# A change to a kernel

A Trainium2 kernel in raw Bass. Each change is traced through the code before it is run; then its result is given, and at the end why.

## The inputs

The reference program's inputs, by name, type and shape:

~~~text
L0_attn_x: float32 [4, 512, 128]
L0_attn_W_q: float32 [128, 128]
L0_attn_b_q: float32 [128]
L0_attn_W_k: float32 [128, 128]
L0_attn_b_k: float32 [128]
L0_attn_W_v: float32 [128, 128]
L0_attn_b_v: float32 [128]
L0_attn_W_o: float32 [128, 128]
L0_attn_b_o: float32 [128]
L0_ffn_ln1_g: float32 [128]
L0_ffn_ln1_b: float32 [128]
L0_ffn_ln2_g: float32 [128]
L0_ffn_ln2_b: float32 [128]
L0_ffn_wq: float32 [128, 128]
L0_ffn_bq: float32 [128]
L0_ffn_wk: float32 [128, 128]
L0_ffn_bk: float32 [128]
L0_ffn_wv: float32 [128, 128]
L0_ffn_bv: float32 [128]
L0_ffn_wo: float32 [128, 128]
L0_ffn_bo: float32 [128]
L0_ffn_gate_w: float32 [128, 8]
L0_ffn_gate_b: float32 [8]
L0_ffn_w1: float32 [8, 128, 512]
L0_ffn_b1: float32 [8, 512]
L0_ffn_w2: float32 [8, 512, 128]
L0_ffn_b2: float32 [8, 128]
L1_attn_w_in: float32 [384, 128]
L1_attn_b_in: float32 [384]
L1_attn_w_out: float32 [128, 128]
L1_attn_b_out: float32 [128]
L1_ffn_wi_w: float32 [512, 128]
L1_ffn_wo_w: float32 [128, 512]
L1_ffn_lora_As: float32 [8, 16, 128]
L1_ffn_lora_Bs: float32 [8, 512, 16]
L1_ffn_top_k_indices: int32 [2]
L1_ffn_top_k_values: float32 [2]
~~~

## The kernel

This version passes the check below. Parts that the changes do not touch are left out, as marked.

~~~python
from contextlib import ExitStack
import concourse.bass as bass
from concourse import mybir
F32 = mybir.dt.float32
BF16 = mybir.dt.bfloat16
I32 = mybir.dt.int32
ALU = mybir.AluOpType
ACT = mybir.ActivationFunctionType
AX = mybir.AxisListType.X
P = 128
NB, S = 4, 512
TB = S // P
H, DH = 16, 8
E, F = 8, 512
FB = F // P
TOPK = 2
RANK = 16
EPS = 1e-5
SCALE = float(1.0 / DH ** 0.5)
MASKED = -1e30
NPROD = 6
KROWS = NPROD * DH
MROWS = 3
QPART = [0, 0, 0, 1, 1, 2]
KPART = [0, 1, 2, 0, 1, 0]
UNITS = 8
LEAD = 3
NPT = 8
PLAN = {
    (0, 0): ["stats+"], (0, 1): ["norm+"], (0, 2): ["hT+"], (0, 3): ["q+"],
    (1, 1): ["m1"], (1, 2): ["k+"], (1, 3): ["v+"],
    (3, 1): ["m2"], (3, 3): ["o0"],
    (5, 1): ["m3"], (5, 3): ["o1"],
    (7, 1): ["m0+"], (7, 3): ["o2"],
}
HEADJOBS = ["stats", "norm", "hT", "q", "k", "v"]
TAIL = ["o3", "onT", "out"]
NOBANK = ("stats", "norm")
def bank_jobs():
    order = []
    for u in range(UNITS):
        for k in range(4):
            order += [j for j in PLAN.get((u, k), []) if j.rstrip("+") not in NOBANK]
    return order + TAIL
BANK = bank_jobs()
BANKHEAD = ["hT", "q", "k", "v", "m0"]
def program(nc, d):
    with ExitStack() as ctx:
        def sb(name, shape, dt=F32):
            return ctx.enter_context(nc.sbuf_tensor(name, shape, dt))
        def sem(name):
            return ctx.enter_context(nc.semaphore(name))
        ps = ctx.enter_context(nc.psum_tensor("ps", [P, 8, 512], F32))
        SH = 7
        shared = ps[:, SH, :]
        shared_t = shared.rearrange("p (i c) -> p i c", c=P)
        pv_bank = ps[:, 6, :]
        NT = TB * (NB + 1)
        x = sb("x", [P, NT, P])
# ... lines 60 to 62 left out
        mv = sb("mv", [P, TB, 2])
        rstd = sb("rstd", [P, TB])
        rstd2 = sb("rstd2", [P, TB])
        lntmp = sb("lntmp", [P, TB])
        minus_half = sb("minus_half", [P, TB])
        hT = sb("hT", [P, S])
        q32 = sb("q32", [P, 2, S])
        rem = sb("rem", [P, 2, S])
        parts = sb("parts", [P, 2, 3, S], BF16)
        qs = [sb(f"qs{i}", [P, H // 2, S], BF16) for i in range(2)]
        ks = [sb(f"ks{i}", [P, H // 2, S], BF16) for i in range(2)]
        va = [sb(f"va{i}", [P, TB, H, 32]) for i in range(2)]
        negm = sb("negm", [P, 2, 2, 2, TB])
        mrem = sb("mrem", [P, 2, 2, TB])
        mpart = sb("mpart", [P, 2, 3, 2 * TB], BF16)
        mrow = sb("mrow", [2 * 3 * 2 * TB, P], BF16)
        pt = sb("pt", [P, NPT, 1024])
        ot = sb("ot", [P, S])
        rc = sb("rc", [P, TB, 4])
        on = sb("on", [P, TB, P])
# ... lines 83 to 96 left out
        bvb = sb("bvb", [P, 3, P])
        bob = sb("bob", [P, 3, P])
        gcol = sb("gcol", [P, 4])
        w1 = sb("w1", [P, E, F])
        w2 = sb("w2", [P, E, FB, P])
        b1c = sb("b1c", [P, E, FB])
        b2r = sb("b2r", [E, P])
        gw = sb("gw", [P, E])
        gbb = sb("gbb", [P, E])
        hTa = sb("hTa", [P, NB, S])
        logit = sb("logit", [P, TB, E])
        lmax = sb("lmax", [P, TB])
        pref_i = sb("pref_i", [P, TB, E], I32)
        pref = sb("pref", [P, TB, E])
        score = sb("score", [P, TB, E])
        smax = sb("smax", [P, TB])
        oneh = sb("oneh", [P, TB, E])
        ohT = sb("ohT", [E, NB, S])
        ohTb = sb("ohTb", [E, NB, S], BF16)
        pick = sb("pick", [E, E, P], BF16)
        ohs = sb("ohs", [E, S])
        relu = pt[:, 0, :].rearrange("p (a c) -> p a c", a=2)
        fold = pt[:, 1, :].rearrange("p (a c) -> p a c", a=2)
        mid = pt[:, 2:4, :].rearrange("p a (b c) -> p (a b) c", b=2)
        wi_raw = pt[:, 4, 0:F].rearrange("p (a c) -> p a c", c=P)
        wo_raw = pt[:, 4, F:2 * F]
        loA = pt[0:RANK, 5, 0:TOPK * P].rearrange("p (a c) -> p a c", a=TOPK)
        loB = pt[:, 5, F:F + TOPK * FB * RANK].rearrange("p (a b c) -> p a b c", a=TOPK, b=FB)
        loBT = pt[0:RANK, 6, :].rearrange("p (a c) -> p a c", a=TOPK)
        wiT = pt[:, 7, 0:F]
        wk = sb("wk", [P, TOPK, F])
        wo2 = sb("wo2", [P, FB, P])
        idx = sb("idx", [1, TOPK], I32)
        tkv = sb("tkv", [P, TOPK])
# ... lines 131 to 133 left out
        lora_loaded = sem("lora_loaded")
        const_done = sem("const_done")
        set_dve = sem("set_dve")
        set_pe = sem("set_pe")
# ... lines 138 to 146 left out
        qk_loaded = [sem("qk_loaded0"), sem("qk_loaded1")]
# ... lines 148 to 150 left out
        m_loaded = sem("m_loaded")
# ... lines 152 to 172 left out
        W = [
# ... lines 174 to 180 left out
        ORDER = [("attn", 0), ("moe", None), ("attn", 1), ("attn", 0), ("moe", None), ("ffn", None),
                 ("attn", 2), ("ffn", None)]
        ATTN_LN, ATTN_BANK = NB + 1, len(BANKHEAD) + NB * len(BANK)
        ATTN_HALVES, ATTN_QUADS = NB * UNITS + LEAD, NB * 4 + 1
        SETUP_BANK = 3 + 2 * TOPK
        ONE = 1
# ... lines 187 to 218 left out
        def tiles(t, b):
            return t[:, bass.ds(b * TB, TB), :] if not isinstance(b, int) else t[:, b * TB:(b + 1) * TB, :]
        def tile(t, b, j):
            return t[:, b * TB + j, :]
        def wait(eng, s, n):
            if not isinstance(n, int) or n > 0:
                eng.wait_ge(s, n)
        def apart(eng, s, n):
            wait(eng, s, n)
            if not isinstance(n, int):
                eng.sem_inc(stood_apart, 1)
        block = ctx.enter_context(nc.Block())
        def ln_stats(v, b, n, src, x_ready):
            if x_ready is not None:
                v.wait_ge(x_done, x_ready)
            wait(v, ln_x, n)
            for j in range(TB):
                v.bn_stats(stats[:, j, :], tile(src, b, j)).then_inc(ln_stat, 1)
            apart(v, ln_stat, n * 8 + 4)
            for j in range(TB):
                v.bn_aggr(mv[:, j, :], stats[:, j, :]).then_inc(ln_stat, 1)
        def ln_pool(g, n, twice):
            def step(i):
                return n * 7 + i
# ... lines 243 to 260 left out
        def ln_norm(v, b, n, bank_n, src, keep):
            v.wait_ge(ln_rstd, n * 7 + 7)
            if bank_n is not None:
                wait(v, bank_full, bank_n)
            if keep:
                for j in range(TB):
                    v.tensor_scalar(tile(res, b, j), tile(src, b, j), mv[:, j, 0:1], rstd[:, j:j + 1],
                                    ALU.subtract, ALU.mult).then_inc(h_kept, 1)
            for j in range(TB):
                ins = v.tensor_scalar(lnx[:, j, :], tile(src, b, j), mv[:, j, 0:1], rstd2[:, j:j + 1],
                                      ALU.subtract, ALU.mult)
            ins.then_inc(ln_x, 1)
        def transpose_ln(pe, n, bank_n):
            pe.wait_ge(ln_x, n + 1)
            wait(pe, bank_free, bank_n)
            for j in range(TB):
                ins = pe.transpose(shared_t[:, j, :], lnx[:, j, :], identf[:, :])
            ins.then_inc(bank_full, 1)
        def numbers(cnt, b, par):
            return dict(b=b, par=par, ln=b + cnt["ln"], half=b * UNITS + cnt["half"], quad=b * 4 + cnt["quad"],
                        unit=b * UNITS + cnt["attn"] * NB * UNITS, prep=b + cnt["prep"],
                        x_ready=b + (cnt["xd"] - NB + 1) if cnt["xd"] else None, ot=b * 4 + (cnt["attn"] * NB * 4 + ONE),
                        kept=b * TB + cnt["kept"],
                        xd=b + cnt["xd"])
        def bank_number(cnt, job, b):
            return b * len(BANK) + (cnt["bank"] + len(BANKHEAD) + BANK.index(job))
        def pass1_tile(pe, w, N, g, hf, r):
            s, i = r // TB, r % TB
            n = (N["half"] + 2 * g + hf) * 8 + r
            t, lo = 2 * g + hf, 64 * s
            q, k = qs[N["par"]], ks[N["par"]]
            width = (i + 1) * P if w["causal"] else S
            wait(pe, max_done, n - 1)
            ins = pe.matmul(ps[:, r % 2, 0:width], q[lo:lo + KROWS, t, i * P:(i + 1) * P],
                            k[lo:lo + KROWS, t, 0:width], start=True, stop=not w["causal"])
            if w["causal"]:
                ins = pe.matmul(ps[:, r % 2, i * P:width], identb[:, :], mask_q[:, :], start=False, stop=True)
            ins.then_inc(p1_ready, 1)
        def rowmax_tile(v, w, N, g, hf, r):
            s, i = r // TB, r % TB
            n = (N["half"] + 2 * g + hf) * 8 + r
            width = (i + 1) * P if w["causal"] else S
            v.wait_ge(p1_ready, n + 1)
            v.tensor_reduce(negm[:, g % 2, s, hf, i:i + 1], ps[:, r % 2, 0:width], AX, ALU.max,
                            negate=True).then_inc(max_done, 1)
        def split_max(g_, N, g, bank_n):
            n = (N["quad"] + g) * 4
            apart(g_, max_done, (N["half"] + 2 * g + 2) * 8)
            apart(g_, m_parts, n)
# ... lines 310 to 312 left out
            apart(g_, m_parts, n + 1)
            g_.tensor_tensor(rem_, src, mpart[:, :, 0, :], ALU.subtract).then_inc(m_parts, 1)
            apart(g_, m_parts, n + 2)
            g_.tensor_copy(mpart[:, :, 1, :], rem_).then_inc(m_parts, 1)
            apart(g_, m_parts, n + 3)
            g_.tensor_tensor(mpart[:, :, 2, :], rem_, mpart[:, :, 1, :], ALU.subtract).then_inc(m_parts, 1)
        def store_max(g_, N, g, bank_n):
            apart(g_, bank_free, bank_n + 1)
            for s in range(2):
                g_.dma_start(qs[N["par"]][64 * s + KROWS:64 * s + KROWS + MROWS, 2 * g:2 * g + 2, :],
                             mrow[24 * s:24 * s + 24, :]).then_inc(m_loaded, 16)
        def slot_cols(w, hf, kb):
            q0 = kb * P if w["causal"] else 0
            if w["causal"]:
                at = {0: 0, 1: S, 2: 0, 3: S - 2 * P}[kb]
            else:
                at = (kb % 2) * S
            return at, at + S - q0, q0
        def slot_width(w, hf):
            return slot_cols(w, hf, 2 * hf + 1)[1]
        def pass2_slot(pe, w, N, u, k):
            g, hf = u // 2, u % 2
            t, lo = 2 * g + k // 2, 64 * (k % 2)
            n = (N["unit"] + u) * 4 + k
            q, kk = qs[N["par"]], ks[N["par"]]
            flat = ps[:, 2 + 2 * (k % 2):4 + 2 * (k % 2), :].rearrange("p a c -> p (a c)")
            if k == 0 and hf == 0:
                pe.wait_ge(m_loaded, (N["quad"] + g + 1) * 32)
            wait(pe, exp_done, (n - 1 if u or k else n) + ONE)
            rows = KROWS + MROWS
            for kb in (2 * hf, 2 * hf + 1):
                a, z, q0 = slot_cols(w, hf, kb)
                ins = pe.matmul(flat[:, a:z], kk[lo:lo + rows, t, kb * P:(kb + 1) * P], q[lo:lo + rows, t, q0:S],
                                start=True, stop=not w["causal"])
                if w["causal"]:
                    ins = pe.matmul(flat[:, a:a + P], identb[:, :], mask_k[:, :], start=False, stop=True)
            ins.then_inc(p2_ready, 1)
        def exp_slot(a, w, N, u, k):
            n = (N["unit"] + u) * 4 + k
            flat = ps[:, 2 + 2 * (k % 2):4 + 2 * (k % 2), :].rearrange("p a c -> p (a c)")
            width = slot_width(w, u % 2)
            a.wait_ge(p2_ready, n + 1)
            if k == 0:
                wait(a, pv_done, N["unit"] + max(u - 1, 0) + ONE)
            a.activation(pt[:, (u % 2) * 4 + k, 0:width], flat[:, 0:width], ACT.Exp).then_inc(exp_done, 1)
        def pv_blocks(pe, w, N, u, second):
            g, hf = u // 2, u % 2
            kb = 2 * hf + second
            a, z, q0 = slot_cols(w, hf, kb)
            if not second:
                pe.wait_ge(exp_done, (N["unit"] + u + 1) * 4 + ONE)
                if hf == 0:
                    wait(pe, ot_ready, N["ot"] + g)
            for j in range(4):
                ins = pe.matmul(pv_bank[32 * j:32 * j + 32, q0:S], va[N["par"]][:, kb, 4 * g + j, :],
                                pt[:, hf * 4 + j, a:z], start=(kb == 0), stop=(kb == TB - 1))
            if second:
                ins.then_inc(pv_done, 1)
        def pe_job(pe, w, cnt, N, job, bn):
            if job == "hT":
                transpose_ln(pe, N["ln"], bn)
            elif job in ("q", "k"):
                wait(pe, bank_free, bn)
                pe.matmul(shared, w["wq" if job == "q" else "wk"], hT[:, :], start=True, stop=True).then_inc(bank_full, 1)
            elif job == "v":
                wait(pe, bank_free, bn)
                for i in range(TB):
                    ins = pe.matmul(shared_t[:, i, :], hT[:, i * P:(i + 1) * P], w["wv"], start=True, stop=True)
                ins.then_inc(bank_full, 1)
            elif job[0] == "m":
                g = int(job[1])
                pe.wait_ge(m_parts, (N["quad"] + g) * 4 + 4)
                apart(pe, bank_free, bn)
                pe.transpose(shared[0:48, 0:P // 2].bitcast(BF16), mpart[:, :, :, :].rearrange("p s r c -> p (s r c)"),
                             identb[:, :]).then_inc(bank_full, 1)
            elif job in ("o0", "o1", "o2", "o3"):
                pe.wait_ge(ot_ready, N["ot"] + int(job[1]) + 1)
                wait(pe, bank_free, bn)
                for i in range(TB):
                    ins = pe.transpose(shared_t[:, i, :], ot[:, i * P:(i + 1) * P], identf[:, :])
                ins.then_inc(bank_full, 1)
            elif job == "onT":
                wait(pe, bank_free, bn)
                for i in range(TB):
                    ins = pe.transpose(shared_t[:, i, :], on[:, i, :], identf[:, :])
                ins.then_inc(bank_full, 1)
            elif job == "out":
                wait(pe, bank_free, bn)
                for i in range(TB):
                    ins = pe.matmul(shared_t[:, i, :], onT[:, i * P:(i + 1) * P], w["wo"], start=True, stop=True)
                ins.then_inc(bank_full, 1)
        def act_job(a, w, cnt, N, job, bn):
# ... lines 405 to 407 left out
            elif job in ("q", "k"):
                c_ = 0 if job == "q" else 1
                col = 2 * w["n"] + c_
                a.wait_ge(bank_full, bn + 1)
                wait(a, split_done, (N["prep"] - 1) * 6 + 3 * c_ + 3)
                a.activation(q32[:, c_, :], shared, ACT.Identity, bias=bcols[:, col:col + 1],
                             scale=SCALE if job == "q" else 1.0).then_inc(bank_free, 1)
                a.wait_ge(bank_free, bn + 1)
                for hv in range(2):
                    wait(a, qk_loaded[hv], N["prep"] * (4 * NPROD * 16))
                a.activation(parts[:, c_, 0, :], q32[:, c_, :], ACT.Copy).then_inc(hi_done, 1)
            elif job[0] == "m":
                a.wait_ge(bank_full, bn + 1)
                wait(a, m_loaded, (N["quad"] + int(job[1])) * 32)
                a.activation(mrow[:, :], shared[0:48, 0:P // 2].bitcast(BF16), ACT.Copy).then_inc(bank_free, 1)
            elif job == "onT":
                a.wait_ge(bank_full, bn + 1)
                a.activation(onT[:, :], shared, ACT.Copy).then_inc(bank_free, 1)
        def ot_copy(a, N, u):
            g = u // 2
            a.wait_ge(pv_done, N["unit"] + u + 1 + ONE)
            a.activation(ot[:, :], pv_bank, ACT.Copy).then_inc(ot_ready, 1)
        def dve_job(v, w, cnt, N, job, bn):
# ... lines 431 to 434 left out
            elif job == "v":
                v.wait_ge(bank_full, bn + 1)
                v.tensor_tensor(va[N["par"]][:, :, :, 0:DH],
                                shared_t.rearrange("p i (h e) -> p i h e", e=DH),
                                bvb[:, w["n"]:w["n"] + 1, :].rearrange("p o (h e) -> p o h e", e=DH)
                                .broadcast_to([P, TB, H, DH]), ALU.add).then_inc(bank_free, 1)
            elif job in ("o0", "o1", "o2", "o3"):
                g = int(job[1])
                v.wait_ge(bank_full, bn + 1)
                o4 = shared_t.rearrange("p i (j e) -> p i j e", e=32)
                v.reciprocal(rc[:, :, :], o4[:, :, :, DH]).then_inc(rc_done, 1)
                v.wait_ge(rc_done, N["ot"] - ONE + g + 1)
                v.tensor_tensor(on[:, :, 32 * g:32 * g + 32].rearrange("p i (j e) -> p i j e", e=DH),
# ... lines 448 to 450 left out
            elif job == "out":
# ... lines 452 to 458 left out
                if w["nan_guard"]:
                    v.tensor_scalar(upd2[:, :, :], upd[:, :, :], 0.0, None, ALU.max).then_inc(guard_done, 1)
                    v.wait_ge(guard_done, N["b"] * 2 + 1)
                    v.scalar_tensor_tensor(upd[:, :, :], upd[:, :, :], 0.0, upd2[:, :, :], ALU.min,
                                           ALU.add).then_inc(guard_done, 1)
                    v.wait_ge(guard_done, N["b"] * 2 + 2)
                v.tensor_tensor(dst, dst, upd[:, :, :], ALU.add).then_inc(x_done, 1)
                v.wait_ge(x_done, N["xd"] + 1)
        def pool_job(g_, w, cnt, N, job, bn):
            if job == "norm":
                ln_pool(g_, N["ln"], w["moe"])
            elif job in ("q", "k"):
                c_ = 0 if job == "q" else 1
                n = N["prep"] * 6 + 3 * c_
                apart(g_, hi_done, N["prep"] * 2 + c_ + 1)
                g_.tensor_tensor(rem[:, c_, :], q32[:, c_, :], parts[:, c_, 0, :], ALU.subtract).then_inc(split_done, 1)
                apart(g_, split_done, n + 1)
                g_.tensor_copy(parts[:, c_, 1, :], rem[:, c_, :]).then_inc(split_done, 1)
                apart(g_, split_done, n + 2)
                g_.tensor_tensor(parts[:, c_, 2, :], rem[:, c_, :], parts[:, c_, 1, :],
# ... lines 479 to 482 left out
        def walk(eng, w, cnt, b, par, scores, job_fn, unit_end=None):
            N, M = numbers(cnt, b, par), numbers(cnt, b + 1, 1 - par)
            for u in range(UNITS):
                for k in range(4):
                    if scores:
                        scores(N, M, u, k)
                    for job in PLAN.get((u, k), []):
                        lead, name = job.endswith("+"), job.rstrip("+")
                        at = "hT+" if name in NOBANK else job
                        job_fn(eng, w, cnt, M if lead else N, name, bank_number(cnt, at, b))
                if unit_end:
                    unit_end(N, M, u)
        def head(eng, w, cnt, job_fn):
            N = numbers(cnt, 0, 0)
            for name in HEADJOBS:
                at = "hT" if name in NOBANK else name
                job_fn(eng, w, cnt, N, name, cnt["bank"] + BANKHEAD.index(at))
            return N
        def lead_of(N, M, u):
            h = u + LEAD
            return (N, h // 2, h % 2) if h < UNITS else (M, (h - UNITS) // 2, h % 2)
        def attention_pe(pe, w, cnt):
            wait(pe, y_free, cnt["y"])
            N0 = head(pe, w, cnt, pe_job)
            for h in range(LEAD):
                if h == 0:
                    pe.wait_ge(qk_loaded[0], (N0["prep"] + 1) * (4 * NPROD * 16))
                for r in range(8):
                    pass1_tile(pe, w, N0, h // 2, h % 2, r)
            pe_job(pe, w, cnt, N0, "m0", cnt["bank"] + BANKHEAD.index("m0"))
            def scores(N, M, u, k):
                pass2_slot(pe, w, N, u, k)
                L, g, hf = lead_of(N, M, u)
                if k == 0 and hf == 0 and g in (0, 2):
                    pe.wait_ge(qk_loaded[g // 2], (L["prep"] + 1) * (4 * NPROD * 16))
                for r in (2 * k, 2 * k + 1):
                    pass1_tile(pe, w, L, g, hf, r)
                if k in (1, 3) and u > 0:
                    pv_blocks(pe, w, N, u - 1, k == 3)
            with pe.Fori(0, NB // 2) as i:
                for par in range(2):
                    b = i * 2 + par
                    walk(pe, w, cnt, b, par, scores, pe_job)
                    N = numbers(cnt, b, par)
                    pv_blocks(pe, w, N, UNITS - 1, False)
                    pv_blocks(pe, w, N, UNITS - 1, True)
                    for job in TAIL:
                        pe_job(pe, w, cnt, N, job, bank_number(cnt, job, b))
        def attention_dve(v, w, cnt):
            N0 = head(v, w, cnt, dve_job)
            wait(v, m_parts, N0["quad"] * 4)
            for h in range(LEAD):
                for r in range(8):
                    rowmax_tile(v, w, N0, h // 2, h % 2, r)
            def scores(N, M, u, k):
                L, g, hf = lead_of(N, M, u)
                for r in (2 * k, 2 * k + 1):
                    if k == 0 and r == 0 and hf == 0:
                        wait(v, m_parts, (L["quad"] + g - 1) * 4)
                    rowmax_tile(v, w, L, g, hf, r)
            with v.Fori(0, NB // 2) as i:
                for par in range(2):
                    b = i * 2 + par
                    walk(v, w, cnt, b, par, scores, dve_job)
                    N = numbers(cnt, b, par)
                    for job in TAIL:
                        dve_job(v, w, cnt, N, job, bank_number(cnt, job, b))
        def attention_act(a, w, cnt):
            N0 = head(a, w, cnt, act_job)
            act_job(a, w, cnt, N0, "m0", cnt["bank"] + BANKHEAD.index("m0"))
            def scores(N, M, u, k):
                exp_slot(a, w, N, u, k)
            def unit_end(N, M, u):
                if u % 2 == 0 and u > 0:
                    ot_copy(a, N, u - 1)
            with a.Fori(0, NB // 2) as i:
                for par in range(2):
                    b = i * 2 + par
                    walk(a, w, cnt, b, par, scores, act_job, unit_end)
                    N = numbers(cnt, b, par)
                    ot_copy(a, N, UNITS - 1)
                    for job in TAIL:
                        act_job(a, w, cnt, N, job, bank_number(cnt, job, b))
        def attention_pool(g_, w, cnt):
            N0 = head(g_, w, cnt, pool_job)
            pool_job(g_, w, cnt, N0, "m0", cnt["bank"] + BANKHEAD.index("m0"))
            with g_.Fori(0, NB // 2) as i:
                for par in range(2):
                    walk(g_, w, cnt, i * 2 + par, par, None, pool_job)
        def stack(sp, N, par):
            for hv in range(2):
                for c_, dst, which in ((0, qs, QPART), (1, ks, KPART)):
                    sp.wait_ge(split_done, N * 6 + 3 * c_ + 3)
                    for s in range(2):
                        lo = 64 * s + 32 * hv
                        for p_ in range(NPROD):
                            r0 = 64 * s + DH * p_
                            sp.dma_start(dst[par][r0:r0 + DH, 4 * hv:4 * hv + 4, :],
                                         parts[lo:lo + 32, c_, which[p_], :]).then_inc(qk_loaded[hv], 16)
        def attention_sync(sp, cnt):
            stack(sp, cnt["prep"], 0)
            with sp.Fori(0, NB // 2) as i:
                for par in range(2):
                    stack(sp, i * 2 + par + 1 + cnt["prep"], 1 - par)
        def moe_pe(pe, cnt):
            def one_batch(b):
                bn = b * 3 + cnt["bank"]
                transpose_ln(pe, b + cnt["ln"], bn)
                pe.wait_ge(bank_free, bn + 1)
                for i in range(TB):
                    ins = pe.matmul(shared_t[:, i, 0:E], hT[:, i * P:(i + 1) * P], gw[:, :], start=True, stop=True)
                ins.then_inc(bank_full, 1)
                pe.wait_ge(route, (b + cnt["moe"] * NB) * 6 + 6)
                for i in range(TB):
                    ins = pe.transpose(shared_t[0:E, i, :], oneh[:, i, :], identf[:, :])
                ins.then_inc(bank_full, 1)
            with pe.Fori(0, NB) as b:
                one_batch(b)
            pe.wait_ge(max_done, (cnt["half"]) * 8)
            pe.wait_ge(bank_free, cnt["bank"] + 3 * NB)
            pe.wait_ge(hta_done, (cnt["moe"] + 1) * NB + ONE)
            with pe.Fori(0, NB) as b:
                n0 = b * (E * FB) + cnt["up"]
                m0 = b * (E * FB) + cnt["mid"]
                pe.wait_ge(ohs_done, b + (cnt["moe"] * NB + 1))
                wait(pe, y_free, b + cnt["y"])
                for i in range(TB):
                    pe.matmul(ps[:, 6, i * P:(i + 1) * P], ohs[:, i * P:(i + 1) * P], b2r[:, :],
                              start=(i == 0), stop=False, skip_group_check=True)
                def down(n):
                    e, fb = n // FB, n % FB
                    pe.wait_ge(mid_done, m0 + n + 1)
                    for i in range(TB):
                        ins = pe.matmul(ps[:, 6, i * P:(i + 1) * P], mid[:, n % 4, i * P:(i + 1) * P],
                                        w2[:, e, fb, :], start=False, stop=(n == E * FB - 1), skip_group_check=True)
                    ins.then_inc(down_done, 1)
                for n in range(E * FB):
                    e, fb = n // FB, n % FB
                    if fb == 0:
                        apart(pe, mid_done, m0 + max(n - FB, 0))
                        pe.matmul(ps[:, 4 + e % 2, :], pick[:, e, :], ohTb[:, b, :], start=True,
                                  stop=True).then_inc(mask_ready, 1)
                    if n >= 4:
                        pe.wait_ge(relu_done, b * (E * FB) + (cnt["relu"] + n - 3))
                    pe.matmul(ps[:, n % 4, :], w1[:, e, fb * P:(fb + 1) * P], hTa[:, b, :], start=True,
                              stop=True).then_inc(up_ready, 1)
                    if n >= 2:
                        down(n - 2)
                down(E * FB - 2)
                down(E * FB - 1)
        def moe_act(a, cnt):
            with a.Fori(0, NB) as b:
# ... lines 635 to 638 left out
                a.wait_ge(bank_full, bn + 3)
                a.activation(ohT[:, b, :], shared[0:E, :], ACT.Copy).then_inc(ohT_done, 1)
                a.activation(ohTb[:, b, :], shared[0:E, :], ACT.Copy).then_inc(bank_free, 1)
            with a.Fori(0, NB) as b:
                for n in range(E * FB):
                    e, fb = n // FB, n % FB
                    a.wait_ge(up_ready, b * (E * FB) + (cnt["up"] + n + 1))
                    wait(a, mid_done, b * (E * FB) + (cnt["mid"] + max(n - 1, 0)))
                    a.activation(relu[:, n % 2, :], ps[:, n % 4, :], ACT.Relu, bias=b1c[:, e, fb:fb + 1])\
                        .then_inc(relu_done, 1)
        def moe_dve(v, cnt):
            with v.Fori(0, NB) as b:
# ... lines 651 to 658 left out
                v.wait_ge(bank_free, bn + 2)
                v.tensor_reduce(lmax[:, :], logit[:, :, :], AX, ALU.max).then_inc(route, 1)
                def spread(t):
                    return t[:, :].rearrange("p (i o) -> p i o", o=1).broadcast_to([P, TB, E])
# ... lines 663 to 666 left out
                v.wait_ge(route, r + 3)
                v.tensor_reduce(smax[:, :], score[:, :, :], AX, ALU.max).then_inc(route, 1)
                v.wait_ge(route, r + 4)
                v.tensor_tensor(oneh[:, :, :], score[:, :, :], spread(smax), ALU.is_equal).then_inc(route, 2)
                v.scalar_tensor_tensor(tiles(x, b), tiles(res, b), 0.5, tiles(x, b), ALU.mult,
                                       ALU.add).then_inc(half_done, 1)
            with v.Fori(0, NB) as b:
                for n in range(E * FB):
# ... lines 675 to 677 left out
                    v.wait_ge(relu_done, b * (E * FB) + (cnt["relu"] + n + 1))
                    wait(v, down_done, b * (E * FB) + (cnt["mid"] + max(n - 3, 0)))
                    v.tensor_tensor(mid[:, n % 4, :], relu[:, n % 2, :], ps[:, 4 + e % 2, :],
                                    ALU.mult).then_inc(mid_done, 1)
# ... lines 682 to 687 left out
        def moe_pool(g_, cnt):
            with g_.Fori(0, NB) as b:
                ln_pool(g_, b + cnt["ln"], False)
                apart(g_, bank_free, b * 3 + (cnt["bank"] + 1))
                g_.tensor_copy(hTa[:, b, :], hT[:, :]).then_inc(hta_done, 1)
            with g_.Fori(0, NB) as b:
                apart(g_, ohT_done, b + (cnt["moe"] * NB + 1))
                apart(g_, down_done, b * (E * FB) + cnt["mid"])
                g_.tensor_copy(ohs[:, :], ohT[:, b, :]).then_inc(ohs_done, 1)
        def ffn_pe(pe, cnt):
            with pe.Fori(0, NB) as b:
# ... lines 699 to 701 left out
            with pe.Fori(0, NB) as b:
                m0 = b * FB + cnt["mid"]
                wait(pe, y_free, b + cnt["y"])
                def down(n):
                    pe.wait_ge(mid_done, m0 + n + 1)
                    for i in range(TB):
                        ins = pe.matmul(ps[:, 6, i * P:(i + 1) * P], mid[:, n, i * P:(i + 1) * P], wo2[:, n, :],
                                        start=(n == 0 and i == 0), stop=(n == FB - 1), skip_group_check=True)
                    ins.then_inc(down_done, 1)
                for n in range(FB):
                    for kx in range(TOPK):
                        if kx == 0:
                            wait(pe, relu_done, b * FB + (cnt["relu"] + max(n - 1, 0)))
                        else:
                            wait(pe, fold_done, b * FB + (cnt["fold"] + max(n - 1, 0)))
                        pe.matmul(ps[:, (2 * n + kx) % 4, :], wk[:, kx, n * P:(n + 1) * P], hTa[:, b, :], start=True,
                                  stop=True).then_inc(up_ready, 1)
                    if n >= 1:
                        down(n - 1)
                down(FB - 1)
        def ffn_act(a, cnt):
            with a.Fori(0, NB) as b:
                a.wait_ge(bank_full, b + (cnt["bank"] + 1))
                a.activation(hTa[:, b, :], shared, ACT.Copy).then_inc(bank_free, 1)
            with a.Fori(0, NB) as b:
                for n in range(FB):
                    a.wait_ge(up_ready, b * (FB * TOPK) + (cnt["up"] + 2 * n + 1))
                    wait(a, mid_done, b * FB + (cnt["mid"] + max(n - 1, 0)))
                    a.activation(relu[:, n % 2, :], ps[:, (2 * n) % 4, :], ACT.Relu).then_inc(relu_done, 1)
        def ffn_dve(v, cnt):
            with v.Fori(0, NB) as b:
                ln_stats(v, b, b + cnt["ln"], x, b + (cnt["xd"] - NB + 1))
                ln_norm(v, b, b + cnt["ln"], b + cnt["bank"], x, False)
            with v.Fori(0, NB) as b:
                for n in range(FB):
                    v.wait_ge(up_ready, b * (FB * TOPK) + (cnt["up"] + 2 * n + 2))
                    wait(v, mid_done, b * FB + (cnt["mid"] + max(n - 1, 0)))
                    v.tensor_scalar(fold[:, n % 2, :], ps[:, (2 * n + 1) % 4, :], 0.0, tkv[:, 1:2], ALU.max,
                                    ALU.mult).then_inc(fold_done, 1)
                    v.wait_ge(fold_done, b * FB + (cnt["fold"] + n + 1))
                    v.wait_ge(relu_done, b * FB + (cnt["relu"] + n + 1))
                    wait(v, down_done, b * FB + (cnt["mid"] + max(n - 3, 0)))
                    v.scalar_tensor_tensor(mid[:, n, :], relu[:, n % 2, :], tkv[:, 0:1], fold[:, n % 2, :], ALU.mult,
                                           ALU.add).then_inc(mid_done, 1)
# ... lines 746 to 750 left out
        def ffn_pool(g_, cnt):
            with g_.Fori(0, NB) as b:
                ln_pool(g_, b + cnt["ln"], False)
# ... lines 754 to 761 left out
        for c_, v_ in enumerate((d["L0_ffn_bq"], d["L0_ffn_bk"], d["L0_attn_b_q"], d["L0_attn_b_k"], b_in[0:P],
                                 b_in[P:2 * P])):
            o = v_.rearrange("(h t s e) -> s h e t", h=2, s=2, e=DH)
            for s in range(2):
                for hv in range(2):
                    wl.append((bcol[64 * s + 32 * hv:64 * s + 32 * hv + 32, c_:c_ + 1], o[s, hv]))
        for j, v_ in enumerate((d["L0_ffn_bv"], d["L0_attn_b_v"], b_in[2 * P:3 * P])):
            wl.append((bvb[:, j, :], v_.partition_broadcast(P)))
# ... lines 770 to 775 left out
            (w2[:, :, :, :].rearrange("p e a h -> p (e a) h"), d["L0_ffn_w2"].rearrange("e (a p) h -> p (e a) h", p=P)),
            (b1c[:, :, :].rearrange("p e a -> p (e a)"), d["L0_ffn_b1"].rearrange("e (a p) -> p (e a)", p=P)),
            (b2r[:, :], d["L0_ffn_b2"]),
            (gw[:, :], d["L0_ffn_gate_w"]),
            (gbb[:, :], d["L0_ffn_gate_b"].partition_broadcast(P)),
            (wi_raw[:, :, :], d["L1_ffn_wi_w"].rearrange("(a p) h -> p a h", p=P)),
            (wo_raw[:, :], d["L1_ffn_wo_w"]),
            (tkv[:, :], d["L1_ffn_top_k_values"].partition_broadcast(P)),
        ]
        NCONST = 23
        @block.sync
        def _(sp):
            sp.dma_start(*loads[0]).then_inc(x_loaded, 16)
            sp.dma_start(idx[:, :], d["L1_ffn_top_k_indices"].rearrange("(o k) -> o k", o=1)).then_inc(idx_loaded, 16)
            for dst, src in wl:
                sp.dma_start(dst, src, allow_slow_non_contiguous=True).then_inc(w_loaded, 16)
            sp.wait_ge(idx_loaded, 16)
            for kx in range(TOPK):
                which = sp.value_load(idx[0:1, kx:kx + 1], min_val=0, max_val=E - 1)
                sp.dma_start(loA[:, kx, :], d["L1_ffn_lora_As"][bass.ds(which, 1), :, :]
                             .rearrange("o r h -> (o r) h")).then_inc(lora_loaded, 16)
                sp.dma_start(loB[:, kx, :, :], d["L1_ffn_lora_Bs"][bass.ds(which, 1), :, :]
                             .rearrange("o (a p) r -> p (o a) r", p=P)).then_inc(lora_loaded, 16)
            sp.wait_ge(const_done, NCONST)
            for kind, w, cnt in phases:
                if kind == "attn":
                    attention_sync(sp, cnt)
            last = phases[-1][2]
            out_t = d["out"].rearrange("b (i p) h -> b p i h", p=P)
            for b in range(NB):
                sp.wait_ge(x_done, last["xd"] + b + 1)
                sp.dma_start(out_t[b], tiles(x, b)).then_inc(out_done, 16)
            sp.wait_ge(out_done, 16 * NB)
            for hv in range(2):
                sp.wait_ge(qk_loaded[hv], c["prep"] * (4 * NPROD * 16))
        @block.gpsimd
        def _(g_):
            done = [0]
            for s in credited:
                g_.sem_inc(s, ONE)
            def const(ins):
                done[0] += 1
                ins.then_inc(const_done, 1)
            const(g_.memset(identf[:, :], 0.0))
            const(g_.memset(identb[:, :], 0.0))
            const(g_.memset(mask_q[:, :], 0.0))
            const(g_.memset(mask_k[:, :], 0.0))
            const(g_.memset(pick[:, :, :], 0.0))
            for i in range(2):
                const(g_.memset(va[i][:, :, :, :], 0.0))
                const(g_.memset(ks[i][:, :, :], 1.0))
            g_.wait_ge(const_done, 9)
            const(g_.affine_select(out=identf[:, :], in_=identf[:, :], compare_op=ALU.not_equal, fill=1.0, base=0,
                                   pattern=[[-1, P]], channel_multiplier=1))
            const(g_.affine_select(out=identb[:, :], in_=identb[:, :], compare_op=ALU.not_equal, fill=1.0, base=0,
                                   pattern=[[-1, P]], channel_multiplier=1))
            const(g_.affine_select(out=mask_q[:, :], in_=mask_q[:, :], compare_op=ALU.is_ge, fill=MASKED, base=0,
                                   pattern=[[-1, P]], channel_multiplier=1))
            const(g_.affine_select(out=mask_k[:, :], in_=mask_k[:, :], compare_op=ALU.is_ge, fill=MASKED, base=0,
                                   pattern=[[1, P]], channel_multiplier=-1))
            const(g_.affine_select(out=pick[:, :, :], in_=pick[:, :, :], compare_op=ALU.not_equal, fill=1.0, base=0,
                                   pattern=[[-1, E], [0, P]], channel_multiplier=1))
            for i in range(2):
                const(g_.memset(va[i][:, :, :, DH:DH + 1], 1.0))
            const(g_.memset(minus_half[:, :], -0.5))
            const(g_.memset(x[:, TB * NB:NT, :], 0.0))
            const(g_.memset(ones_col[:, :], 1.0))
            const(g_.memset(zero_col[:, :], 0.0))
            const(g_.iota(pref_i[:, :, :], pattern=[[0, TB], [-1, E]], base=E, channel_multiplier=0))
            g_.wait_ge(const_done, 21)
            const(g_.tensor_copy(pref[:, :, :], pref_i[:, :, :]))
            g_.wait_ge(const_done, 22)
            const(g_.memset(upd2[:, 0, 0:1], 0.0))
            assert done[0] == NCONST
            g_.wait_ge(const_done, NCONST)
            for kind, w, cnt in phases:
                if kind == "attn":
                    attention_pool(g_, W[w], cnt)
                elif kind == "moe":
                    moe_pool(g_, cnt)
                else:
                    ffn_pool(g_, cnt)
            apart(g_, m_loaded, c["quad"] * 32)
        @block.vector
        def _(v):
            v.wait_ge(const_done, NCONST)
            v.wait_ge(x_loaded, 16)
            v.wait_ge(w_loaded, 16 * len(wl))
            bn = 0
            def leave(dst, src=shared):
                nonlocal bn
                v.wait_ge(bank_full, bn + 1)
                v.tensor_copy(dst, src).then_inc(bank_free, 1)
                bn += 1
            leave(wT[:, :, :].rearrange("p a c -> p (a c)"))
            v.wait_ge(bank_free, 1)
            v.tensor_copy(bcols[:, :], bcol[:, :]).then_inc(set_dve, 1)
            v.wait_ge(set_dve, 1)
            v.tensor_scalar(bcols[:, 0:6:2], bcol[:, 0:6:2], SCALE, None, ALU.mult).then_inc(set_dve, 1)
            for j, src in enumerate((wraw[:, 0, :], wraw[:, 1, :], wraw[:, 4, :], wraw[:, 5, :], wT[:, 0, :],
                                     wT[:, 1, :])):
                o = src.rearrange("p (h t s e) -> p s h e t", h=2, s=2, e=DH)
                for s in range(2):
                    for hv in range(2):
                        v.tensor_copy(wperm[:, j, 64 * s + 32 * hv:64 * s + 32 * hv + 32]
                                      .rearrange("p (e t) -> p e t", e=DH), o[:, s, hv]).then_inc(set_dve, 1)
            leave(wiT[:, :])
            leave(wo2[:, :, :].rearrange("p a c -> p (a c)"))
            for kx in range(TOPK):
                leave(loBT[:, kx, :], shared[0:RANK, :])
            for kx in range(TOPK):
                v.wait_ge(bank_full, bn + 1)
                v.tensor_tensor(wk[:, kx, :], shared, wiT[:, :], ALU.add).then_inc(bank_free, 1)
                bn += 1
            assert bn == SETUP_BANK
            for kind, w, cnt in phases:
                if kind == "attn":
                    attention_dve(v, W[w], cnt)
                elif kind == "moe":
                    moe_dve(v, cnt)
                else:
                    ffn_dve(v, cnt)
        SET_DVE = 2 + 6 * 4
        @block.scalar
        def _(a):
            a.wait_ge(const_done, NCONST)
            a.wait_ge(w_loaded, 16 * len(wl))
            a.wait_ge(set_dve, SET_DVE)
            for kind, w, cnt in phases:
                if kind == "attn":
                    attention_act(a, W[w], cnt)
                elif kind == "moe":
                    moe_act(a, cnt)
                else:
                    ffn_act(a, cnt)
        @block.tensor
        def _(pe):
            pe.wait_ge(const_done, NCONST)
            pe.wait_ge(w_loaded, 16 * len(wl))
            bn = 0
            def flip(pairs):
                nonlocal bn
                wait(pe, bank_free, bn)
                for dst, src in pairs:
                    ins = pe.transpose(dst, src, identf[:, :])
                ins.then_inc(bank_full, 1)
                bn += 1
            flip([(shared_t[:, i, :], wraw[:, 8 + i, :]) for i in range(4)])
            flip([(shared_t[:, i, :], wi_raw[:, i, :]) for i in range(FB)])
            flip([(shared_t[:, i, :], wo_raw[:, i * P:(i + 1) * P]) for i in range(FB)])
            pe.wait_ge(lora_loaded, 16 * 2 * TOPK)
            for kx in range(TOPK):
                flip([(shared_t[0:RANK, i, :], loB[:, kx, i, :]) for i in range(FB)])
            for kx in range(TOPK):
                wait(pe, bank_free, bn)
                pe.matmul(shared, loA[:, kx, :], loBT[:, kx, :], start=True, stop=True).then_inc(bank_full, 1)
                bn += 1
            pe.wait_ge(set_dve, SET_DVE)
            for kind, w, cnt in phases:
                if kind == "attn":
                    attention_pe(pe, W[w], cnt)
                elif kind == "moe":
                    moe_pe(pe, cnt)
                else:
                    ffn_pe(pe, cnt)
NAMES = ["L0_attn_x", "L0_attn_W_q", "L0_attn_b_q", "L0_attn_W_k", "L0_attn_b_k", "L0_attn_W_v", "L0_attn_b_v",
# ... lines 942 to 946 left out
def kernel(**inputs):
# ... lines 948 to 952 left out
    for name in NAMES:
        a = np.ascontiguousarray(inputs[name])
        arrays[f"in_{name}"] = a
        d[name] = nc.dram_tensor(f"in_{name}", a.shape, mybir.dt.from_np(a.dtype), kind="ExternalInput").ap()
    shape = inputs["L0_attn_x"].shape
    d["out"] = nc.dram_tensor("out_dram", shape, F32, kind="ExternalOutput").ap()
# ... lines 959 to 961 left out
~~~

## The check

Each version is built for the chip and then run in the instruction-level simulator with its race detector on. The run must end, and the outputs must be finite and agree with the reference within bounds. A version can fail by a data race, a semaphore race, a deadlock, NaN or inf, wrong values, a read of memory that it has not written, or a refusal by the build. The simulator fills memory that was never written with NaN and refuses most reads of bytes that still belong to an earlier tile.

## Change 1, to the kernel above

~~~diff
--- before.py
+++ after.py
@@ -25,6 +25,7 @@
 KPART = [0, 1, 2, 0, 1, 0]
 UNITS = 8
 LEAD = 3
+STACKED = (2 * 2 * NPROD + 2) * 16
 NPT = 8
 PLAN = {
     (0, 0): ["stats+"], (0, 1): ["norm+"], (0, 2): ["hT+"], (0, 3): ["q+"],
@@ -69,7 +70,7 @@
         q32 = sb("q32", [P, 2, S])
         rem = sb("rem", [P, 2, S])
         parts = sb("parts", [P, 2, 3, S], BF16)
-        qs = [sb(f"qs{i}", [P, H // 2, S], BF16) for i in range(2)]
+        qs = [sb(f"qs{i}", [P, 2, H // 2, S], BF16) for i in range(2)]
         ks = [sb(f"ks{i}", [P, H // 2, S], BF16) for i in range(2)]
         va = [sb(f"va{i}", [P, TB, H, 32]) for i in range(2)]
         negm = sb("negm", [P, 2, 2, 2, TB])
@@ -103,7 +104,6 @@
         b2r = sb("b2r", [E, P])
         gw = sb("gw", [P, E])
         gbb = sb("gbb", [P, E])
-        hTa = sb("hTa", [P, NB, S])
         logit = sb("logit", [P, TB, E])
         lmax = sb("lmax", [P, TB])
         pref_i = sb("pref_i", [P, TB, E], I32)
@@ -111,13 +111,15 @@
         score = sb("score", [P, TB, E])
         smax = sb("smax", [P, TB])
         oneh = sb("oneh", [P, TB, E])
-        ohT = sb("ohT", [E, NB, S])
-        ohTb = sb("ohTb", [E, NB, S], BF16)
+        mzero = sb("mzero", [MROWS, 4, S], BF16)
         pick = sb("pick", [E, E, P], BF16)
         ohs = sb("ohs", [E, S])
         relu = pt[:, 0, :].rearrange("p (a c) -> p a c", a=2)
         fold = pt[:, 1, :].rearrange("p (a c) -> p a c", a=2)
         mid = pt[:, 2:4, :].rearrange("p a (b c) -> p (a b) c", b=2)
+        hTa = pt[:, 4:6, :].rearrange("p a (b c) -> p (a b) c", b=2)
+        ohT = pt[0:E, 6:8, :].rearrange("p a (b c) -> p (a b) c", b=2)
+        ohTb = pt[0:E, 1, :].bitcast(BF16).rearrange("p (a c) -> p a c", a=NB)
         wi_raw = pt[:, 4, 0:F].rearrange("p (a c) -> p a c", c=P)
         wo_raw = pt[:, 4, F:2 * F]
         loA = pt[0:RANK, 5, 0:TOPK * P].rearrange("p (a c) -> p a c", a=TOPK)
@@ -287,12 +289,12 @@
         def pass1_tile(pe, w, N, g, hf, r):
             s, i = r // TB, r % TB
             n = (N["half"] + 2 * g + hf) * 8 + r
-            t, lo = 2 * g + hf, 64 * s
+            t = 2 * g + hf
             q, k = qs[N["par"]], ks[N["par"]]
             width = (i + 1) * P if w["causal"] else S
             wait(pe, max_done, n - 1)
-            ins = pe.matmul(ps[:, r % 2, 0:width], q[lo:lo + KROWS, t, i * P:(i + 1) * P],
-                            k[lo:lo + KROWS, t, 0:width], start=True, stop=not w["causal"])
+            ins = pe.matmul(ps[:, r % 2, 0:width], q[:, s, t, i * P:(i + 1) * P], k[:, t, 0:width], start=True,
+                            stop=not w["causal"])
             if w["causal"]:
                 ins = pe.matmul(ps[:, r % 2, i * P:width], identb[:, :], mask_q[:, :], start=False, stop=True)
             ins.then_inc(p1_ready, 1)
@@ -319,7 +321,7 @@
         def store_max(g_, N, g, bank_n):
             apart(g_, bank_free, bank_n + 1)
             for s in range(2):
-                g_.dma_start(qs[N["par"]][64 * s + KROWS:64 * s + KROWS + MROWS, 2 * g:2 * g + 2, :],
+                g_.dma_start(qs[N["par"]][64 * s + KROWS:64 * s + KROWS + MROWS, s, 2 * g:2 * g + 2, :],
                              mrow[24 * s:24 * s + 24, :]).then_inc(m_loaded, 16)
         def slot_cols(w, hf, kb):
             q0 = kb * P if w["causal"] else 0
@@ -332,17 +334,16 @@
             return slot_cols(w, hf, 2 * hf + 1)[1]
         def pass2_slot(pe, w, N, u, k):
             g, hf = u // 2, u % 2
-            t, lo = 2 * g + k // 2, 64 * (k % 2)
+            t, s = 2 * g + k // 2, k % 2
             n = (N["unit"] + u) * 4 + k
             q, kk = qs[N["par"]], ks[N["par"]]
             flat = ps[:, 2 + 2 * (k % 2):4 + 2 * (k % 2), :].rearrange("p a c -> p (a c)")
             if k == 0 and hf == 0:
                 pe.wait_ge(m_loaded, (N["quad"] + g + 1) * 32)
             wait(pe, exp_done, (n - 1 if u or k else n) + ONE)
-            rows = KROWS + MROWS
             for kb in (2 * hf, 2 * hf + 1):
                 a, z, q0 = slot_cols(w, hf, kb)
-                ins = pe.matmul(flat[:, a:z], kk[lo:lo + rows, t, kb * P:(kb + 1) * P], q[lo:lo + rows, t, q0:S],
+                ins = pe.matmul(flat[:, a:z], kk[:, t, kb * P:(kb + 1) * P], q[:, s, t, q0:S],
                                 start=True, stop=not w["causal"])
                 if w["causal"]:
                     ins = pe.matmul(flat[:, a:a + P], identb[:, :], mask_k[:, :], start=False, stop=True)
@@ -414,7 +415,7 @@
                              scale=SCALE if job == "q" else 1.0).then_inc(bank_free, 1)
                 a.wait_ge(bank_free, bn + 1)
                 for hv in range(2):
-                    wait(a, qk_loaded[hv], N["prep"] * (4 * NPROD * 16))
+                    wait(a, qk_loaded[hv], N["prep"] * STACKED)
                 a.activation(parts[:, c_, 0, :], q32[:, c_, :], ACT.Copy).then_inc(hi_done, 1)
             elif job[0] == "m":
                 a.wait_ge(bank_full, bn + 1)
@@ -506,7 +507,7 @@
             N0 = head(pe, w, cnt, pe_job)
             for h in range(LEAD):
                 if h == 0:
-                    pe.wait_ge(qk_loaded[0], (N0["prep"] + 1) * (4 * NPROD * 16))
+                    pe.wait_ge(qk_loaded[0], (N0["prep"] + 1) * STACKED)
                 for r in range(8):
                     pass1_tile(pe, w, N0, h // 2, h % 2, r)
             pe_job(pe, w, cnt, N0, "m0", cnt["bank"] + BANKHEAD.index("m0"))
@@ -514,7 +515,7 @@
                 pass2_slot(pe, w, N, u, k)
                 L, g, hf = lead_of(N, M, u)
                 if k == 0 and hf == 0 and g in (0, 2):
-                    pe.wait_ge(qk_loaded[g // 2], (L["prep"] + 1) * (4 * NPROD * 16))
+                    pe.wait_ge(qk_loaded[g // 2], (L["prep"] + 1) * STACKED)
                 for r in (2 * k, 2 * k + 1):
                     pass1_tile(pe, w, L, g, hf, r)
                 if k in (1, 3) and u > 0:
@@ -571,14 +572,18 @@
                     walk(g_, w, cnt, i * 2 + par, par, None, pool_job)
         def stack(sp, N, par):
             for hv in range(2):
-                for c_, dst, which in ((0, qs, QPART), (1, ks, KPART)):
+                for c_, which in ((0, QPART), (1, KPART)):
                     sp.wait_ge(split_done, N * 6 + 3 * c_ + 3)
                     for s in range(2):
                         lo = 64 * s + 32 * hv
                         for p_ in range(NPROD):
                             r0 = 64 * s + DH * p_
-                            sp.dma_start(dst[par][r0:r0 + DH, 4 * hv:4 * hv + 4, :],
+                            dst = qs[par][r0:r0 + DH, s] if c_ == 0 else ks[par][r0:r0 + DH]
+                            sp.dma_start(dst[:, 4 * hv:4 * hv + 4, :],
                                          parts[lo:lo + 32, c_, which[p_], :]).then_inc(qk_loaded[hv], 16)
+                for s in range(2):
+                    sp.dma_start(qs[par][64 * s + KROWS:64 * s + KROWS + MROWS, s, 4 * hv:4 * hv + 4, :],
+                                 mzero[:, :, :]).then_inc(qk_loaded[hv], 16)
         def attention_sync(sp, cnt):
             stack(sp, cnt["prep"], 0)
             with sp.Fori(0, NB // 2) as i:
@@ -782,7 +787,7 @@
             (wo_raw[:, :], d["L1_ffn_wo_w"]),
             (tkv[:, :], d["L1_ffn_top_k_values"].partition_broadcast(P)),
         ]
-        NCONST = 23
+        NCONST = 26
         @block.sync
         def _(sp):
             sp.dma_start(*loads[0]).then_inc(x_loaded, 16)
@@ -807,7 +812,7 @@
                 sp.dma_start(out_t[b], tiles(x, b)).then_inc(out_done, 16)
             sp.wait_ge(out_done, 16 * NB)
             for hv in range(2):
-                sp.wait_ge(qk_loaded[hv], c["prep"] * (4 * NPROD * 16))
+                sp.wait_ge(qk_loaded[hv], c["prep"] * STACKED)
         @block.gpsimd
         def _(g_):
             done = [0]
@@ -824,7 +829,9 @@
             for i in range(2):
                 const(g_.memset(va[i][:, :, :, :], 0.0))
                 const(g_.memset(ks[i][:, :, :], 1.0))
-            g_.wait_ge(const_done, 9)
+                const(g_.memset(qs[i][:, :, :, :].rearrange("p s t c -> p (s t c)").bitcast(F32), 0.0))
+            const(g_.memset(mzero[:, :, :], 0.0))
+            g_.wait_ge(const_done, 12)
             const(g_.affine_select(out=identf[:, :], in_=identf[:, :], compare_op=ALU.not_equal, fill=1.0, base=0,
                                    pattern=[[-1, P]], channel_multiplier=1))
             const(g_.affine_select(out=identb[:, :], in_=identb[:, :], compare_op=ALU.not_equal, fill=1.0, base=0,
@@ -842,9 +849,9 @@
             const(g_.memset(ones_col[:, :], 1.0))
             const(g_.memset(zero_col[:, :], 0.0))
             const(g_.iota(pref_i[:, :, :], pattern=[[0, TB], [-1, E]], base=E, channel_multiplier=0))
-            g_.wait_ge(const_done, 21)
+            g_.wait_ge(const_done, 24)
             const(g_.tensor_copy(pref[:, :, :], pref_i[:, :, :]))
-            g_.wait_ge(const_done, 22)
+            g_.wait_ge(const_done, 25)
             const(g_.memset(upd2[:, 0, 0:1], 0.0))
             assert done[0] == NCONST
             g_.wait_ge(const_done, NCONST)
~~~

### Trace

1. Hunks in order.
 - `STACKED = (2*2*NPROD+2)*16` = 416.
 - `qs[i]` becomes [P, 2, 4, S] bf16, with a plane per s.
 - The separate tensors `hTa`, `ohT` and `ohTb` go. `hTa` becomes `pt[:,4:6]`, `ohT` becomes `pt[0:8,6:8]`, and `ohTb` becomes a bf16 view of `pt[0:8,1]`.
 - `mzero` [3, 4, S] bf16 is new.
 - `pass1_tile` and `pass2_slot` contract over all 128 partitions.
 - `store_max` writes into plane s.
 - The `qk_loaded` targets in act_job, attention_pe and the SP tail use STACKED.
 - `stack` gains two zeroing DMAs per hv onto the max rows.
 - Constants: two `qs` memsets and one `mzero` memset; waits 9→12, 21→24, 22→25, 23→26.

2. Constant counts. The first group is identf, identb, mask_q, mask_k and pick (5), then three per i (6), then mzero (1), giving 12. Next come 5 affine_selects, 2 va memsets, minus_half, x, ones_col, zero_col and iota, 12 more, giving 24. `pref` is 25 and `upd2` is 26. All agree with NCONST. The fp32 bitcast of 4096 bf16 per partition is 2048 words, a whole number, on SBUF, so it is legal for Pool.

3. Space. Removed per partition: hTa 8192, ohT 8192 and ohTb 4096, together 20480 bytes. Added: qs 2×4096 and mzero 4096, together 12288 bytes. The total shrinks.

4. `qk_loaded` count. Per stack and hv, there are 2 values of c_ × 2 of s × 6 = 24 DMAs plus 2 zeroing DMAs, so 26×16 = 416. Could increments of two stacks mix in one wait? ACT waits for both semaphores at `N["prep"] * STACKED` before writing `parts` and raising `hi_done`, and SP starts the next stack only after `split_done`, which follows `hi_done`. The previous stack has therefore landed in full first. No mixing.

5. Contraction values. For s=0, plane 0 of qs has product rows 0..47, max rows 48..50 and zeros elsewhere. ks holds real rows in 0..47 and 64..111, and ones from its memset in 48..63 and 112..127. In pass 1 the three max rows meet ones, so they must be zero; this is what `mzero` is for. In pass 2 they carry the negated max. Rows 51..63 and 64..127 of the plane are memset zero and never written by a DMA, because r0 lies in 64s..64s+40 of plane s. Every ks byte is initialised, so no NaN arises there. Both operands start at partition 0, which is legal, and a causal 512-column output fits its bank.

6. Shapes. `qs[par][r0:r0+8, s]` then `[:, 4hv:4hv+4, :]` is 8×4×512 = 16384 elements, against parts 32×512 = 16384. The zeroing DMA is 3×4×512 on both sides. The max store has 3×2×512 = 3072 against 24×128 = 3072. Each matches.

7. Aliases on pt. Does moe overwrite live attention data? Pool writes hTa after `bank_free`, which ACT raises after PE's `bank_full` for moe's hT. PE is past the last pv_blocks by then, and the Trainium skill's TensorE page states that matmuls complete in program order. ohT and ohTb are written by ACT after `bank_full`. In moe, slot 0 holds relu, slot 1 holds ohTb, slots 2-3 hold mid, 4-5 hTa and 6-7 ohT, with no overlap; moe does not use fold. In the printed ffn, fold takes slot 1 only after a new `up_ready`, behind PE's last mask matmul. At the next attention, exp waits for `p2_ready`, which is behind PE's hTa reads and behind its `ohs_done` waits for Pool's reads of ohT. These orders hold.

8. Zeroing DMAs inside one attention. At b=1, SP runs stack for batch 2 into qs[0]. Its earlier users include batch 0's pass 1, pass 2 and max stores. Each store g was awaited by PE with `pe.wait_ge(m_loaded, (N["quad"] + g + 1) * 32)`. PE then did the q+ job at (0,3) of batch 1, ACT and Pool followed, and `split_done` let SP go. That is ordered. Later, batch 2's m0 store follows `max_done`, which follows pass 1, which follows PE's wait for qk_loaded[0]. Stores g=2,3 touch tiles 4..7 and follow the wait for qk_loaded[1]. Ordered as well.

9. The boundary between attentions. The walk at b=NB-1=3 (par 1) also runs the lead jobs for M, the surplus batch 4 with par 0. At (7,1) `m0+` makes Pool's `store_max` write `qs[0][64s+48:64s+51, s, 0:2, :]`. `ATTN_QUADS = NB * 4 + 1` = 17 counts this store. For the first attention, taking quad 0, it brings m_loaded from 16×32 = 512 to 544. Who waits for 544? PE's largest wait in that attention is b=3, g=3: (12+3+1)×32 = 512. ACT's own m0+ wait there is (16)×32 = 512, before the store. Pool issues the DMA and moves on; its only printed m_loaded wait is `apart(g_, m_loaded, c["quad"] * 32)` after all phases.

10. The next attention has quad=17. Its ACT wait `(N["quad"] + 0) * 32` = 544 stands in job m0, after head jobs hT, q, k and v. Meanwhile SP's `stack(sp, cnt["prep"], 0)` needs only `split_done` from head q and k, then issues `mzero` into `qs[0][64*s + KROWS:..., s, 0:4, :]`. This includes the same rows and tiles 0:2. The chain to SP is ACT q/k → `hi_done` → Pool subtractions and copies → `split_done`; it starts before ACT's 544 wait. PE's head pass 1 reads those rows too, with only qk_loaded[0] waited.

11. Could another edge close it? Pool's earlier issue is not a completion: the Trainium skill's DMA page says that only the full completion semaphore shows data landed, and DMAs have no order between them, even on one queue. Here they come from Pool and SP. The SP chain's `qk_loaded` waits cover SP's DMAs, not the surplus batch's store. The printed moe waits, and those of ffn, never name m_loaded. Before the change these rows were next written by store_max, behind the ACT wait at 544, and pass 1 stopped at KROWS, so no wait was needed. ORDER also has attn 1 directly followed by attn 0, which repeats the exposure with no phase between.

12. Partly left out: split_max, pool_job, act_job, dve_job, ln_pool, moe_act, moe_dve, ffn_pe, ffn_dve. No printed line of theirs supplies this edge, and their unseen lines are not guessed at.

13. Weighing. Counts, shapes, space, pt aliases and in-attention ordering hold. The surplus batch's max store into qs[0] and the next attention's zeroing of the same bytes are two unordered DMA writes, and pass 1 may also read around the late store. Timing would usually let the store land long before, so values would likely be right, but a race detector looks at ordering. The forecast is a data race at the second attention phase's head.

Verdict before the run: it fails with a data race (chance of passing: 12 in 100).

### Result

The version failed with a data race.

~~~text
RaceCondition: Single-core race (core 0)
WRITE(qs0) without proper synchronization with prior op WRITE(qs0) that updates m_loaded to 528, but this WRITE only waited on m_loaded >= 512. Both are SDMA packets (numbered per (queue, engine) ring, over the whole run, in the order their producers registered them): prior is packets on SWDGE queue 0 (qPoolDynamic) engines 0,1,2 (#32 on engine 0); current is packets on HWDGE queue of SP (qSPDynamicHW) engines 0,1,2 (#343 on engine 0): different DMA queues, and nothing but a waited semaphore orders packets across queues. Remedy: wait the earlier DMA's semaphore before issuing the later one.
Prior Instruction I-1455 :  PL DMACopy out=[dt.bfloat16@qs0_set+393216:[[8192, 3], [128, 8], [1, 128]]] in=[dt.bfloat16@mrow_set:[[128, 24], [1, 1], [1, 128]]] queue=qPoolDynamic mode=Copy oob_is_err=True cce_op=AluOpType.bypass single_packet=False ant_dge_precooked=False  update:S[m_loaded]+=16
Current Instruction I-366 :  SP DMACopy out=[dt.bfloat16@qs0_set+393216:[[8192, 3], [1, 2048]]] in=[dt.bfloat16@mzero_set:[[2048, 3], [1, 2048]]] queue=qSPDynamicHW mode=Copy oob_is_err=True cce_op=AluOpType.bypass single_packet=False ant_dge_precooked=False  update:S[qk_loaded0]+=16
~~~

## Why change 1 failed

Another version passed the same check. Against the failing version:

~~~diff
--- before.py
+++ after.py
@@ -570,7 +570,8 @@
             with g_.Fori(0, NB // 2) as i:
                 for par in range(2):
                     walk(g_, w, cnt, i * 2 + par, par, None, pool_job)
-        def stack(sp, N, par):
+        def stack(sp, N, par, quads):
+            wait(sp, m_loaded, quads * 32)
             for hv in range(2):
                 for c_, which in ((0, QPART), (1, KPART)):
                     sp.wait_ge(split_done, N * 6 + 3 * c_ + 3)
@@ -585,10 +586,10 @@
                     sp.dma_start(qs[par][64 * s + KROWS:64 * s + KROWS + MROWS, s, 4 * hv:4 * hv + 4, :],
                                  mzero[:, :, :]).then_inc(qk_loaded[hv], 16)
         def attention_sync(sp, cnt):
-            stack(sp, cnt["prep"], 0)
+            stack(sp, cnt["prep"], 0, cnt["quad"])
             with sp.Fori(0, NB // 2) as i:
                 for par in range(2):
-                    stack(sp, i * 2 + par + 1 + cnt["prep"], 1 - par)
+                    stack(sp, i * 2 + par + 1 + cnt["prep"], 1 - par, (i * 2 + par) * 4 + max(cnt["quad"], 1))
         def moe_pe(pe, cnt):
             def one_batch(b):
                 bn = b * 3 + cnt["bank"]
~~~

The two writes in the message overlap. Offset 393216 is 48 × 8192, row `KROWS` of plane 0. I-1455 is the `s = 0` DMA of `store_max` for `g = 0` (1024 elements per row, tiles 0:2). I-366 is the `mzero` DMA of `stack` for `hv = 0` (tiles 0:4).

528 is 33 × 16, the first DMA of the 17th store. That is the surplus `m0+` store, issued in the walk of b = 3 for batch 4, into `qs[0]`. `ATTN_QUADS = NB * 4 + 1` counts it. I-366 is likely the head `stack(sp, cnt["prep"], 0)` of the second attention. The SP chain there is `hi_done`, then `split_done`. Behind it stand only m_loaded waits up to 16 × 32 = 512, so nothing orders the 17th store.

In the passing kernel these rows were written only by `store_max`, held by ACT's `wait(a, m_loaded, ...)` at 544 in the next `m0`, and pass 1 stopped at `KROWS`.

The repair adds `wait(sp, m_loaded, quads * 32)` and passes `cnt["quad"]` = 17, hence 544, which covers both DMAs. That is a cure.

The rule is in the message ("nothing but a waited semaphore orders packets across queues") and on the Trainium skill's DMA page, so a chip gives no order either. A late store would leave stale maxima in rows that pass 1 now reads. How often it would be late, and the effect on the output, is not run.

The trace in hindsight. The forecast was right. Steps 9 and 10 decided it: the surplus store brings m_loaded "from 16×32 = 512 to 544", and the next head's `mzero` write does not wait for it. The message's 528 and 512 match. Steps 9 and 10 hold, but three figures are false. `H // 2` is 8, so `qs[i]` is [P, 2, 8, S] and not [P, 2, 4, S] (step 1), and its memset covers 8192 bf16, or 4096 words, per partition (step 2). In step 3 the added bytes are 2×8192 + 4096 = 20480, equal to the 20480 removed, so the total of these tensors stays the same and does not shrink. Step 7 rests on left-out lines where it says of moe's `bank_free` "which ACT raises": those lines of `moe_act` are not printed. The result settles step 12's doubt, since no unseen line supplied the edge. The later pass shows no other fault met by the check in the aliases, shapes or counts. The read by pass 1 around the late store is not named in the message; in the passing version it stands behind the new SP wait through `qk_loaded`.

To carry over. When a change adds a DMA write to rows that another queue's DMA also fills, find the last such store of the preceding phase, surplus iterations included, and check that the issuing engine's chain of waits reaches that store's full semaphore count.
